# A change to a kernel

A Trainium2 kernel in raw Bass. Each change is traced through the code before it is run; then its result is given, and at the end why.

## The inputs

From the reference program:

~~~python
kernel_name = 'mk_gnn_preln_d4_gnn_r64_3d1b52'
~~~

The reference program's inputs, by name, type and shape:

~~~text
x: float32 [100000, 64]
src: int32 [50000]
dst: int32 [50000]
edge_attr_64: float32 [50000, 64]
L0_gnn_W3: float32 [128, 64]
L0_gnn_b3: float32 [128]
L0_gnn_W4: float32 [64, 128]
L0_gnn_b4: float32 [64]
L1_gnn_W: float32 [64, 64]
L1_gnn_b: float32 [64]
L1_gnn_eps: float32 []
L2_gnn_attn_w: float32 [1, 128]
L2_gnn_temp: float32 [9]
~~~

## The kernel

This version passes the check below. Parts that the changes do not touch are left out, as marked.

~~~python
_N, _E, _D = 100000, 50000, 64
def _build(nc, x, src, dst, edge_attr, W3, b3, W4, b4, W1, b1, eps, attn_w, temp, out):
    import math
    from contextlib import ExitStack
    import concourse.bass as bass
    from concourse import mybir
    f32, f16, i32 = mybir.dt.float32, mybir.dt.float16, mybir.dt.int32
    ALU = mybir.AluOpType
    ACT = mybir.ActivationFunctionType
    AXX = mybir.AxisListType.X
    ds = bass.ds
    P = 128
    N, E, D = _N, _E, _D
    HID = W3.shape[0]
    CH = 14
    NCH = 28
# ... lines 17 to 23 left out
    AW = D + 3
    REG = EP + 1
# ... lines 26 to 36 left out
    K2 = temp.shape[0] - 1
    K3 = 10
    logs = [math.log(2.0 + i) for i in range(1, K3 + 2)]
    mix = [v / sum(logs) for v in logs]
    ctx = ExitStack()
    with ctx:
        def sb(name, shape, dt=f32):
            return ctx.enter_context(nc.sbuf_tensor(name, shape, dt))
        def sem(name):
            return ctx.enter_context(nc.semaphore(name))
# ... lines 47 to 52 left out
        alt_d = dram("alt_d", [REG, AW])
        alt_e = dram("alt_e", [REG, D])
        even_d = dram("even_d", [REG, AW])
# ... lines 56 to 72 left out
        idxD = sb("idxD", [P, CH * K3], i32)
# ... lines 74 to 80 left out
        after = sb("after", [P, COLS])
# ... lines 82 to 104 left out
        shortI = sb("shortI", [1, 1], i32)
        allcT = sb("allcT", [P, P])
        c0T = sb("c0T", [P, P])
        noendT = sb("noendT", [1, P])
        ident = sb("ident", [P, P])
        w3 = sb("w3", [P, 2, D])
        w4 = sb("w4", [D, HID])
        w1 = sb("w1", [D, 2, D])
        w3T = sb("w3T", [P, HID])
        w4T = sb("w4T", [HID, D])
        w1T = sb("w1T", [P, D])
        w1Te = sb("w1Te", [P, D])
        b3c = sb("b3c", [HID, 1])
        b4b = sb("b4b", [P, D])
# ... lines 119 to 124 stand in the diff
        lneps = sb("lneps", [P, 1])
        zrow = sb("zrow", [1, AW])
        G = sb("G", [P, 2, CH, AW])
        idxs = sb("idxs", [P, 2, CH], i32)
        look = sb("look", [P, 2, CH])
        vals = sb("vals", [P, 2, CH])
        pair = sb("pair", [P, 2, CH, 2])
        xin = sb("xin", [P, 2, CH, D])
        own = xin
        SL = 2 * CH * D
        shared = sb("shared", [P, 2 * SL + 4 * P])
        assert CH * P == SL
        U = shared[0:HID, 0:SL].rearrange("p (h q n) -> p h q n", h=2, q=CH // 2)
        ea = shared[:, SL:2 * SL].rearrange("p (s j f) -> p s j f", s=2, j=CH)
        DT = shared[:, 2 * SL:2 * SL + 2 * P].rearrange("p (a b) -> p a b", a=2)
        ET = shared[:, 2 * SL + 2 * P:2 * SL + 4 * P].rearrange("p (a b) -> p a b", a=2)
        carry = sb("carry", [P, AW])
# ... lines 142 to 148 left out
        rowsD = sb("rowsD", [P, CH, AW])
        rowsE = sb("rowsE", [P, CH, D])
        hT = sb("hT", [P, CH // 2, P])
# ... lines 152 to 156 left out
        FR = sb("FR", [P, 2, AW])
        spare = sb("spare", [P, CH, D])
        tcar = sb("tcar", [P, AW])
# ... lines 160 to 170 left out
        mrep = sb("mrep", [P, AW])
        row = sb("row", [1, 2, P + 1])
        fm = sb("fm", [P, 8])
# ... lines 174 to 206 left out
        TR = ctx.enter_context(nc.psum_tensor("TR", [P, 1024], f32))
        HP = ctx.enter_context(nc.psum_tensor("HP", [P, 4, 512], f32))
        TR1 = ctx.enter_context(nc.psum_tensor("TR1", [P, 1024], f32))
        MI = HP[:, 3, :]
        HALF = LOB // 2
        HI = HP[:, 0:2, 0:HALF]
        iotas = sem("iotas")
        cleared = sem("cleared")
        loaded = sem("loaded")
        weightsT = sem("weightsT")
        wcopied = sem("wcopied")
        dve_step = sem("dve_step")
# ... lines 219 to 268 left out
        dif_ready = sem("dif_ready")
        exp_ready = sem("exp_ready")
# ... lines 271 to 275 left out
        conv_ready = sem("conv_ready")
# ... lines 277 to 293 left out
        staged_loaded = [sem("staged_loaded0"), sem("staged_loaded1")]
# ... lines 295 to 301 left out
        class Reached:
            def __init__(self, eng, name, start=0):
                self.eng, self.reg = eng, eng.alloc_register(name)
                eng.reg_mov(self.reg, start)
            def more(self, n):
                self.eng.reg_add(self.reg, self.reg, n)
                return self.reg
            def skip(self, n):
                self.eng.reg_add(self.reg, self.reg, n)
        FIRST = 1
        sp_waited, pool_waited, pe_waited = sem("sp_waited"), sem("pool_waited"), sem("pe_waited")
        def cols(t, c, n=CH):
            return t[:, ds(c * n, n)]
        def seats(table, first, c):
            return table[first:first + EP, :].rearrange("(p j) f -> p j f", p=P)[:, ds(c * CH, CH), :]
        def seat_rows(k, c):
            return seats(tab, SEAT0 + KINDS.index(k) % 2 * EP, c)
        def node_rows(k, first):
            rows = tab[ds(first * NK, NK * TILE), :].rearrange("(p j k) f -> p j k f", p=P, k=NK)
            return rows[:, :, KINDS.index(k), :]
        def nodes(table, first):
            return table[ds(first, TILE), :].rearrange("(p j) f -> p j f", p=P)
# ... lines 324 to 328 left out
        TR_OF = [TR, TR1]
        HALF_CH = CH // 2
        PIECES = [[(0, CH)], [(0, HALF_CH), (HALF_CH, CH)]]
        PARTS = [(0, 5), (5, 10), (10, CH)]
        SPLIT = NCH - K3
        EARLY = CH * SPLIT
        DEAD = CH * K3
        assert SPLIT % 2 == 0 and K3 % 2 == 0 and len(dead_rows) == K3
# ... lines 337 to 347 left out
        def staged_rows(k, c):
            at = KINDS.index(k) * D
            return staged[:, ds(c * CH, CH), at:at + D]
        LEVELS = 4
        DURING = [8, 4, 2, 1, 0, 2]
        PAIRS = NT // 2 - 1
        block = ctx.enter_context(nc.Block())
        @block.sync
        def _(sp):
            r_used = [Reached(sp, f"sp_used{s}", FIRST) for s in (0, 1)]
            r_xf = [Reached(sp, f"sp_xf{s}", FIRST) for s in (0, 1)]
            sp.dma_start(w3[:, 0, :], W3).then_inc(loaded, 16)
            sp.dma_start(w3[:, 1, :], W3).then_inc(loaded, 16)
            sp.dma_start(w4[:, :], W4).then_inc(loaded, 16)
            sp.dma_start(w1[:, 0, :], W1).then_inc(loaded, 16)
            sp.dma_start(w1[:, 1, :], W1).then_inc(loaded, 16)
            sp.dma_start(b3c[:, :], b3.unsqueeze(1)).then_inc(loaded, 16)
            for t, v in ((b4b, b4), (b1b, b1), (tempb, temp)):
# ... lines 366 to 371 stand in the diff
                sp.dma_start(t[0:B, :], v[sh:sh + B * COLS].rearrange("(p j) -> p j", j=COLS))\
                    .then_inc(loaded, 16)
                sp.dma_start(t[B:P, 0:LASTP - sh], v[B * COLS + sh:E].unsqueeze(0)).then_inc(loaded, 16)
            sp.dma_start(prev0[0:1, 1:COLS], dst[0:COLS - 1].unsqueeze(0)).then_inc(loaded, 16)
            sp.dma_start(prev0[1:B, :], dst[COLS - 1:B * COLS - 1].rearrange("(p j) -> p j", j=COLS))\
                .then_inc(loaded, 16)
            sp.dma_start(prev0[B:P, 0:LASTP + 1], dst[B * COLS - 1:E].unsqueeze(0)).then_inc(loaded, 16)
            sp.wait_ge(map_cleared, 1)
            sp.dma_start(seatmap.rearrange("(p j) f -> p (j f)", p=NHI), smap[0:NHI, :]).then_inc(map_init, 16)
            sp.wait_ge(zeros_ready, 1)
            for t, z in ((even_d, ZERO), (alt_d, ZERO), (even_e, ZERO), (alt_e, ZERO)):
                sp.dma_start(t[z:z + 1, :], zrow[:, 0:t.shape[1]]).then_inc(zeros_stored, 16)
            def load_tiles(first, last):
                with sp.Fori(first, last) as i:
# ... lines 386 to 402 left out
            def store_edges(c, s):
                sp.wait_ge(edges_gathered[s], r_eg[s].more(16 * CH))
                sp.sem_inc(sp_waited, 1)
                sp.dma_start(seats(attr, 0, c), edge_slot[s]).then_inc(edges_stored[s], 16)
# ... lines 407 to 425 left out
            def load_staged(k, c, s):
# ... lines 427 to 429 left out
                sp.dma_start(G[:, s, :, 0:D], staged_rows(k, c)).then_inc(staged_loaded[s], 16)
            for n, k in enumerate("abc"):
# ... lines 432 to 446 left out
                def load_own(c, s):
# ... lines 448 to 450 left out
                    sp.dma_start(own[:, s, :, :], seat_rows(k, c)).then_inc(own_loaded[s], 16)
                    if k == "c":
                        sp.dma_start(ea[:, s, :, :], seats(attr, 0, c)).then_inc(ea_loaded[s], 16)
                with sp.Fori(0, SPLIT // 2) as i:
                    for s in (0, 1):
                        load_own(2 * i + s, s)
                        r_raw[s].skip(16)
                sp.wait_ge(staged_ready, n + 1)
                with sp.Fori(0, K3 // 2) as i:
                    for s in (0, 1):
                        load_own(2 * i + (SPLIT + s), s)
                        load_staged(k, 2 * i + s, s)
            for s in (0, 1):
                r_used[s].skip(SPLIT // 2)
                r_raw[s].skip(16 * (SPLIT // 2))
            sp.wait_ge(staged_ready, 4)
            with sp.Fori(0, K3 // 2) as i:
                for s in (0, 1):
                    sp.wait_ge(used[s], r_used[s].reg)
# ... lines 470 to 475 stand in the diff
            for n in range(K3):
                sp.wait_ge(dead_ready, n + 1)
                sp.dma_start(seats(alt_e, 0, SPLIT + (n - 1) % K3), dead_rows[(n - 1) % K3]).then_inc(dead_stored, 16)
        @block.gpsimd
        def _(pool):
            r_step = Reached(pool, "pool_steps")
            r_used = [Reached(pool, f"pool_used{s}", FIRST) for s in (0, 1)]
            r_raw = [Reached(pool, f"pool_raw{s}", FIRST) for s in (0, 1)]
            r_lk = [Reached(pool, f"pool_lk{s}") for s in (0, 1)]
            r_seat = [Reached(pool, f"pool_seat{s}") for s in (0, 1)]
            r_fs2 = [Reached(pool, f"pool_found{s}") for s in (0, 1)]
            r_fg = Reached(pool, "pool_fg")
            r_fr = Reached(pool, "pool_fr")
# ... lines 489 to 493 left out
            def last_row(table):
                pool.reg_add(bound, zero, table.shape[0] - 1)
            def gather(to, table, index, s):
                pool.indirect_dma_start(to, None, table, bass.IndirectOffsetOnAxis(ap=index, axis=0),
                                        bounds_check=bound, oob_is_err=False).then_inc(s, 16)
            def scatter(table, index, frm, s):
                pool.indirect_dma_start(table, bass.IndirectOffsetOnAxis(ap=index, axis=0), frm, None,
# ... lines 501 to 602 left out
            def attr_rows(c, first):
# ... lines 604 to 607 left out
                for h in (0, 1):
                    if not first:
# ... lines 610 to 646 left out
            def edge_rows(c, s, first=False):
                if not first:
# ... lines 649 to 666 left out
            def refill(k):
                many = pool.value_load(againI[0:1, 1:2], min_val=0, max_val=1)
                with pool.If(many > 0):
                    with pool.Fori(0, K3) as c:
# ... lines 671 to 678 left out
                        pool.dma_start(staged_rows(k, c), spare[:, :, :]).then_inc(refilled, 16)
# ... lines 680 to 683 left out
            def tail_rows(first, n):
                last_row(edge_attr)
                for c in range(first, first + n):
# ... lines 687 to 693 left out
                    pool.dma_start(seats(attr, 0, c), ea[:, s, :, :]).then_inc(tail_stored[s], 16)
            def sweep(k):
                refill(k)
                with pool.Fori(0, SPLIT // 2) as i:
# ... lines 698 to 711 left out
                for s in (0, 1):
                    r_used[s].skip(K3 // 2)
                    r_raw[s].skip(16 * (K3 // 2))
            def narrow_sweep(table, k, W, done, rest, widths=WI):
                wide_to = pool.value_load(widths[0:1, ds(k, 1)], min_val=0, max_val=COLS)
                with pool.Fori(0, NCH // 2) as i:
                    with pool.If(i * (2 * CH) < wide_to):
                        for s in (0, 1):
# ... lines 720 to 731 left out
                            last_row(table)
                            for j in range(CH):
                                gather(G[:, s, j, 0:W], table, idxs[:, s, j:j + 1], rest if s == 1 and j >= HALF_CH else done[s])
            def front_sums(table, at, last, W):
# ... lines 736 to 738 left out
                last_row(table)
                gather(tcar[:, 0:W], table, fidx[:, last:last + 1], f_gathered)
                gather(FR[:, 0, 0:W], table, fidx[:, at:at + 1], f_gathered)
            def front_rows(table, col, frm, wait=True):
                pool.wait_ge(f_ready, r_fr.more(1))
                pool.sem_inc(pool_waited, 1)
                last_row(table)
                scatter(table, fidx[:, col:col + 1], frm, f_stored)
# ... lines 747 to 775 left out
            def attention_end(to):
                front_sums(to, F_SEAT, F_TSEAT, AW)
# ... lines 778 to 781 left out
            attention_end(alt_d)
            with pool.Fori(1, K2 // 2) as n:
                for table, to, k in ((alt_d, even_d, 2 * n), (even_d, alt_d, 2 * n + 1)):
                    narrow_sweep(table, k, AW, gathered, gathered_rest)
                    attention_end(to)
            narrow_sweep(alt_d, K2, AW, gathered, gathered_rest)
            attention_end(even_d)
# ... lines 789 to 793 left out
            r_es = Reached(pool, "pool_es", 16 * CH * K3)
# ... lines 795 to 801 left out
            def last_step(table, to, k):
                narrow_sweep(table, k, D, gathered3, gathered3_rest, WP)
                early_rows(0, CH - 4)
                pool.wait_ge(dead_stored, 16 * K3)
# ... lines 806 to 812 left out
            with pool.Fori(1, K3 // 2) as n:
                last_step(alt_e, even_e, 2 * n)
                last_step(even_e, alt_e, 2 * n + 1)
            last_step(alt_e, even_e, K3)
# ... lines 817 to 822 left out
            with pool.Fori(1, K3 + 1) as k:
# ... lines 824 to 836 left out
        def _(act):
# ... lines 838 to 842 left out
            r_dif = Reached(act, "act_dif")
# ... lines 844 to 847 left out
            def turn_copy(R, T=TR):
                q = R // 2
                for a, b in ((0, min(q, 4)), (4, q)):
                    if b > a:
                        act.wait_ge(rowsT_ready, r_rt.more(1))
                        last = nc.scalar.activation(hT[:, a:b, :].rearrange("p a b -> p (a b)"),
                                                    T[:, a * P:b * P], ACT.Copy)
                last.then_inc(rowsT_copied, 1)
            def hidden_relu(R):
                q = R // 2
                for g, (a, b) in enumerate(((0, min(q, 4)), (4, q))):
                    if b > a:
                        act.wait_ge(hid_ready, r_hid.more(1))
                        for h in (0, 1):
                            last = nc.scalar.activation(U[:, h, a:b, :].rearrange("p a b -> p (a b)"),
                                                        HP[:, 2 * h + g, 0:(b - a) * P], ACT.Relu,
                                                        bias=b3c[:, 0:1])
                last.then_inc(hid_copied, 1)
            def hidden(R):
                turn_copy(R)
# ... lines 868 to 871 left out
            def store_raw(to, s, W):
                act.wait_ge(raw_ready, r_raw.more(1))
                act.dma_start(to, G[:, s, :, 0:W]).then_inc(raw_stored[s], 16)
            def exps():
                act.wait_ge(dif_ready, r_dif.more(1))
                nc.scalar.activation(expd[:, :], dif[:, :], ACT.Exp).then_inc(exp_ready, 1)
# ... lines 878 to 891 left out
            for t, n in ((even_d, HALF_CH), (even_e, CH)):
# ... lines 893 to 897 left out
            r_conv = Reached(act, "act_conv")
            r_cc = Reached(act, "act_cc")
            def conv_rows(s):
                act.wait_ge(dense_stored["e"][s], r_be[s].reg)
                r_be[s].skip(16)
                act.wait_ge(conv_ready, r_conv.more(1))
                nc.scalar.activation(row_be[s][:, :, :].rearrange("p a b -> p (a b)"),
                                     TR_OF[s][:, 0:CH * D], ACT.Copy).then_inc(conv_copied, 1)
                act.wait_ge(conv_copied, r_cc.more(1))
            def store_a(s, first):
                store_rows(node_rows("a", first), row_ac[s][:, :, :], dense_stored["a"][s])
            def store_d(s, first):
                store_rows(node_rows("d", first), row_d[s][:, :, 0:D], dense_stored["d"][s])
            def rows_b(s, first):
                conv_rows(s)
                act.dma_start(node_rows("b", first), row_be[s][:, :, :]).then_inc(dense_stored["b"][s], 16)
            def store_e(s, first):
                act.wait_ge(rows_ready, r_rows.more(1))
                act.dma_start(nodes(out, first), xout[:, s, :, :]).then_inc(out_stored[s], 16)
                act.dma_start(node_rows("e", first), row_be[s][:, :, :]).then_inc(dense_stored["e"][s], 16)
            def rows_c(s, first):
                root(CH)
                store_rows(node_rows("c", first), row_ac[s][:, :, :], dense_stored["c"][s])
            def dense_half(s, now, before, o, other):
                root(CH)
                turn_copy(CH, TR_OF[o])
                r_conv.skip(1)
                store_a(s, now)
                if before is not None:
                    store_d(s, before)
                turn_copy(CH, TR_OF[s])
# ... lines 929 to 948 left out
            turn_copy(CH, TR_OF[1])
# ... lines 950 to 969 left out
            def raw_and_hidden(c, s, before=None):
                store_raw(seats(raw, 0, c), s, D)
                if before is not None:
                    store_rows(seat_rows("b", before), rowsB[:, :, :], stored["b"])
                turn_copy(CH, TR_OF[s])
# ... lines 975 to 982 left out
            with act.Fori(0, NCH // 2) as i:
                for s in (0, 1):
                    store_raw(seats(raw, 0, 2 * i + s), s, D)
# ... lines 986 to 988 left out
            def raw_and_turn(c, s):
                store_raw(seats(raw, 0, c), s, D)
                turn_copy(CH, TR_OF[s])
            def rows_of_d(c):
                root(CH)
                store_rows(seat_rows("d", c), rowsD[:, :, 0:D], stored["d"])
            raw_and_turn(0, 0)
            with act.Fori(0, NCH // 2 - 1) as i:
                raw_and_turn(2 * i + 1, 1)
                rows_of_d(2 * i)
                raw_and_turn(2 * i + 2, 0)
                rows_of_d(2 * i + 1)
            raw_and_turn(NCH - 1, 1)
            rows_of_d(NCH - 2)
# ... lines 1003 to 1023 stand in the diff
                    store_rows(seat_rows("e", 2 * i + s), row_be[s][:, :, :], seats_stored["e"][s])
            root(2)
            def step_e(table, first, k):
                wide_to = act.value_load(WP[0:1, ds(k, 1)], min_val=0, max_val=COLS)
                with act.Fori(0, NCH // 2) as i:
                    with act.If(i * (2 * CH) < wide_to):
                        for s in (0, 1):
                            store_raw(seats(table, first, 2 * i + s), s, D)
            with act.Fori(0, K3 // 2) as n:
                step_e(alt_e, 0, 2 * n + 1)
                step_e(even_e, 0, 2 * n + 2)
        @block.tensor
        def _(pe):
# ... lines 1037 to 1042 left out
            def turn(rows, R, T=TR):
                for q in range(R // 2):
                    last = nc.tensor.transpose(T[:, q * P:(q + 1) * P],
                                               rows[:, 2 * q:2 * q + 2, :].rearrange("p a b -> p (a b)"),
                                               ident[:, :])
                    if q == 3 or q == R // 2 - 1:
                        last.then_inc(rowsT_ready, 1)
                pe.wait_ge(rowsT_copied, r_rt.more(1))
                pe.sem_inc(pe_waited, 1)
            def hidden(rows, R, T=TR):
                turn(rows, R, T)
                q = R // 2
                for g, (a, b) in enumerate(((0, min(q, 4)), (4, q))):
                    if b > a:
                        for h in (0, 1):
                            last = nc.tensor.matmul(HP[:, 2 * h + g, 0:(b - a) * P],
                                                    w3T[h * D:(h + 1) * D, :],
                                                    hT[h * D:(h + 1) * D, a:b, :].rearrange("p a b -> p (a b)"),
                                                    start=True, stop=True)
                        last.then_inc(hid_ready, 1)
                pe.wait_ge(hid_copied, r_hid.more(1))
                pe.sem_inc(pe_waited, 1)
                for r in range(R):
                    last = nc.tensor.matmul(T[:, r * D:(r + 1) * D], U[:, r % 2, r // 2, :], w4T[:, :],
                                            start=True, stop=True)
                last.then_inc(conv_ready, 1)
            def linear(rows, R, T=TR, w=w1T):
                turn(rows, R, T)
                for r in range(R):
                    h = r % 2
                    at = h * 512 + r // 2 * D
                    last = nc.tensor.matmul(T[:, at:at + D], hT[h * D:(h + 1) * D, r // 2, :],
                                            w[h * D:(h + 1) * D, :], start=True, stop=True)
                last.then_inc(conv_ready, 1)
            def turn_one(to, frm, n):
                pe.wait_ge(to_turn, r_turn.more(1))
# ... lines 1079 to 1085 stand in the diff
                                ident[0:D, 0:D]).then_inc(weightsT, 1)
            for _ in range(2):
                turn_one(MI[:, 0:P], allcT[:, :], P)
            turn_one(MI[0:1, 0:P], noend[:, :], P)
            turn_one(MI[0:1, 0:P], fm[:, 0:1], P)
            turn_one(MI[:, 128:129], row[:, 1, 0:P], 1)
            def count_nodes(j, first, last):
                pe.wait_ge(hot_ready, r_hot.more(1))
                pe.sem_inc(pe_waited, 1)
                for h in (0, 1):
                    end = nc.tensor.matmul(HI[0:NHI, h, :], hot_hi[:, j % NHOT, 0:NHI],
                                           hot_lo[:, j % NHOT, h * HALF:(h + 1) * HALF],
                                           start=first, stop=last)
                end.then_inc(hot_used, 1)
# ... lines 1100 to 1107 left out
            def dense_products(s):
                pe.wait_ge(rows_ready, r_rows.more(1))
                pe.sem_inc(pe_waited, 1)
                hidden(row_ac[s], CH, TR_OF[s])
            def dense_linear(s):
                pe.wait_ge(rows_ready, r_rows.more(1))
                pe.sem_inc(pe_waited, 1)
                linear(row_ac[s], CH, TR_OF[s], w1Te)
# ... lines 1116 to 1130 left out
            with pe.Fori(0, NCH // 2):
                for s in (0, 1):
                    pe.wait_ge(mixed_ready, r_mix.more(1))
                    pe.sem_inc(pe_waited, 1)
                    hidden([agg, xm][s], CH, TR_OF[s])
            carry_turns(D)
            pe.wait_ge(mixed_ready, r_mix.more(1))
            pe.sem_inc(pe_waited, 1)
            hidden(agg, 2)
            carry_turns(D)
            with pe.Fori(0, NCH // 2):
                for s in (0, 1):
                    pe.wait_ge(mixed_ready, r_mix.more(1))
                    pe.sem_inc(pe_waited, 1)
                    linear([rowsA, rowsB][s], CH, TR_OF[s])
            carry_turns(D)
            pe.wait_ge(mixed_ready, r_mix.more(1))
            pe.sem_inc(pe_waited, 1)
            linear(agg, 2)
            def spread_turns():
# ... lines 1151 to 1156 stand in the diff
                turn_one(MI[0:AW, 0:P], tcar[:, :], P)
                turn_one(MI[:, 128:128 + AW], IT[0:AW, :], AW)
                spread_turns()
            with pe.Fori(0, K3):
                carry_turns(D)
        @block.vector
        def _(dve):
            v = nc.vector
            r_sd = Reached(dve, "dve_sd")
            r_exp = Reached(dve, "dve_exp")
            r_conv = Reached(dve, "dve_conv")
            r_turned = Reached(dve, "dve_turned")
            r_stored = {k: Reached(dve, f"dve_st_{k}", FIRST) for k in "bcd"}
            r_seats = {k: [Reached(dve, f"dve_seats_{k}{s}", FIRST) for s in (0, 1)] for k in "ae"}
# ... lines 1171 to 1173 left out
            r_staged = [Reached(dve, f"dve_staged{s}") for s in (0, 1)]
# ... lines 1175 to 1183 left out
            def nth():
                steps[0] += 1
                return steps[0]
# ... lines 1187 to 1200 left out
            v.memset(zrow[:, AW - 1:AW], 1.0).then_inc(dve_step, 1)
# ... lines 1202 to 1209 left out
            v.memset(rowsD[:, :, AW - 1:AW], 1.0)
            v.memset(row_d[1][:, :, D:D + 2], 0.0)
            v.memset(FR[:, :, :], 0.0)
            v.memset(X[:, FC + 1:XC, :], 0.0)
            v.memset(dinv[:, :], 0.0)
            v.memset(dnorm[:, :], 0.0)
            v.memset(WB[:, :], float(COLS))
            v.memset(tmpB[:, :], 0.0)
            v.memset(depth, 0.0)
            v.memset(got, 0.0)
            v.memset(offs[:, :], float(ZERO))
            v.memset(fm[:, :], 0.0).then_inc(dve_step, 1)
            dve.wait_ge(dve_step, nth())
            dve.wait_ge(iotas, 1)
# ... lines 1224 to 1230 stand in the diff
            v.tensor_scalar(eps1[:, :], eps1[:, :], 1.0, None, ALU.add).then_inc(dve_step, 1)
            dve.wait_ge(dve_step, nth())
            v.scalar_tensor_tensor(end0, goes0, float(BIG), dst0, ALU.mult, ALU.add).then_inc(dve_step, 1)
            dve.wait_ge(dve_step, nth())
            dve.sem_inc(ends_ready, 1)
            v.tensor_copy(c0[:, :], cont0[:, 0:1]).then_inc(dve_step, 1)
            dve.wait_ge(dve_step, nth())
            v.memset(cont0[:, 0:1], 0.0)
            v.tensor_tensor_scan(tmpA[:, :], goes0, tmpB[:, :], 1.0, ALU.mult, ALU.add)
            v.tensor_tensor_scan(after0[:, ::-1], goes0[:, ::-1], tmpB[:, ::-1], 1.0, ALU.mult, ALU.add).then_inc(dve_step, 1)
            dve.wait_ge(dve_step, nth())
            v.tensor_tensor(allc[:, :], tmpA[:, COLS - 2:COLS - 1], c0[:, :], ALU.mult)
            v.tensor_copy(noend[:, :], tmpA[:, COLS - 1:COLS])
            v.tensor_copy(hm[:, 0:1], c0[:, :])
# ... lines 1245 to 1279 left out
            v.tensor_copy(fm[:, 0:1], tmpA[:, COLS - 1:COLS]).then_inc(dve_step, 1)
# ... lines 1281 to 1326 left out
            def norm(xr, to, R):
                m_sum, m_dif, m2, var, sd, rs = (lnw[:, k, 0:R] for k in range(6))
                for r in range(R):
                    last = v.bn_stats(st[:, r, :], xr[:, r, :])
                last.then_inc(dve_step, 1)
# ... lines 1332 to 1341 left out
                for a0, a1 in (PARTS if R == CH else [(0, R)]):
# ... lines 1343 to 1350 left out
            def dots(to, R, which=(0, 1)):
                for k in which:
                    v.tensor_tensor(xm[:, 0:R, :], to[:, :, 0:D], flat_rows(attn[:, k * D:(k + 1) * D], R),
                                    ALU.mult).then_inc(dve_step, 1)
                    dve.wait_ge(dve_step, nth())
                    v.tensor_reduce(to[:, :, D + k:D + k + 1], xm[:, 0:R, :], AXX, ALU.add).then_inc(dve_step, 1)
                    dve.wait_ge(dve_step, nth())
            def attention_row(to, xr, R):
                dots(to, R, (1,))
# ... lines 1360 to 1375 left out
            def dense_c(s):
                xs = xin[:, s, :, :]
                r_conv.skip(1)
# ... lines 1379 to 1384 left out
            def dense_d(s):
                xs = xin[:, s, :, :]
                after_linear(xs, CH, TR_OF[s])
# ... lines 1388 to 1404 left out
            def after_linear(xr, R, T=TR):
# ... lines 1406 to 1408 left out
                dve.wait_ge(conv_ready, r_conv.more(1))
# ... lines 1410 to 1412 left out
                for a0, a1 in (PARTS if R == CH else [(0, R)]):
# ... lines 1414 to 1416 left out
            def stage_d(xr, R, ready, T=TR):
                after_linear(xr, R, T)
                dve.wait_ge(stored["d"], r_stored["d"].reg)
                if ready is rows_ready:
# ... lines 1421 to 1431 left out
            v.memset(row_d[1][:, :, AW - 1:AW], 1.0).then_inc(dve_step, 1)
# ... lines 1433 to 1541 left out
            v.tensor_copy(fm[:, 0:1], p512[:, :])
# ... lines 1543 to 1545 left out
            v.tensor_scalar(flags, pos, fm[:, 0:1], None, ALU.add).then_inc(dve_step, 1)
# ... lines 1547 to 1603 left out
            v.scalar_tensor_tensor(fm[:, 0:1], noend[:, :], -1.0, c0[:, :], ALU.mult, ALU.mult).then_inc(dve_step, 1)
            dve.wait_ge(dve_step, nth())
            v.tensor_tensor(tend[:, :], after[:, :], ends[:, :], ALU.mult)
            v.tensor_tensor(fm[:, 0:1], fm[:, 0:1], c0[:, :], ALU.add)
# ... lines 1608 to 1611 left out
            v.tensor_scalar(front[:, :], front[:, :], fm[:, 0:1], None, ALU.mult).then_inc(dve_step, 1)
# ... lines 1613 to 1736 left out
            for k in range(1, K3 + 1):
                v.memset(again[:, k:k + 1], float(COLS - k * CH if k > 1 else EARLY))
            v.memset(again[:, K3 + 1:16], float(COLS))
# ... lines 1740 to 1747 left out
            v.memset(turns[:, 1, 1:2], SPLIT // 2)
# ... lines 1749 to 1772 left out
            def sums(s, W, go, j0, j1):
                for j in range(j0, j1):
                    before = carry[:, 0:W] if j == j0 else G[:, s, j - 1, 0:W]
# ... lines 1776 to 1778 left out
                v.tensor_copy(carry[:, 0:W], G[:, s, j1 - 1, 0:W]).then_inc(dve_step, 1)
                dve.wait_ge(dve_step, nth())
            def chain(s, W, go, j0=0, j1=CH):
                for j in range(j0, j1):
# ... lines 1783 to 1786 left out
                if j1 == CH:
# ... lines 1788 to 1802 left out
            def stage_b(m, o, dv, R, ready, s=None):
                v.tensor_tensor(agg[:, 0:R, :], m, o, ALU.add).then_inc(dve_step, 1)
                dve.wait_ge(dve_step, nth())
                if s is not None:
# ... lines 1807 to 1811 left out
                if s is not None:
                    r_stored["b"].skip(16)
                dve.wait_ge(conv_ready, r_conv.more(1))
# ... lines 1815 to 1819 left out
            def rows_here(s, late):
                if late:
                    dve.wait_ge(staged_loaded[s], r_staged[s].more(16))
                else:
                    dve.wait_ge(gathered[s], r_gat[s].more(16 * CH))
            def sums_a(c, s, late):
# ... lines 1826 to 1828 left out
                rows_here(s, late)
                chain(s, D, chn[:, 2 * s, :])
                dve.wait_ge(own_loaded[s], r_own[s].more(16))
                v.tensor_tensor(mixed[s][:, :, :], G[:, s, :, 0:D], own[:, s, :, :], ALU.add).then_inc(dve_step, 1)
# ... lines 1833 to 1837 left out
            def rows_of_b(s):
                dve.wait_ge(stored["b"], r_stored["b"].reg)
                r_stored["b"].skip(16)
                dve.wait_ge(conv_ready, r_conv.more(1))
                v.tensor_tensor(rowsB[:, :, :], TR_OF[s][:, 0:CH * D].rearrange("p (a b) -> p a b", b=D),
# ... lines 1843 to 1847 left out
            with dve.Fori(0, SPLIT // 2 - 1) as i:
# ... lines 1849 to 1853 left out
            sums_a(SPLIT - 1, 1, False)
            rows_of_b(0)
            sums_a(SPLIT, 0, True)
            rows_of_b(1)
            with dve.Fori(SPLIT // 2, NCH // 2 - 1) as i:
# ... lines 1859 to 1872 left out
            def stage_c(m, o, dv, xr, R, ready, s=None):
                v.tensor_tensor(agg[:, 0:R, :], m, o, ALU.add).then_inc(dve_step, 1)
                dve.wait_ge(dve_step, nth())
                if s is not None:
                    dve.sem_inc(used[s], 1)
                parts = PARTS if R == CH else [(0, R)]
                for a0, a1 in parts:
# ... lines 1880 to 1882 left out
                for a0, a1 in parts:
# ... lines 1884 to 1886 left out
                for a0, a1 in parts:
# ... lines 1888 to 1891 left out
                if s is not None:
# ... lines 1893 to 1896 left out
            for first, last, late in ((0, SPLIT, False), (SPLIT, NCH, True)):
                with dve.Fori(first // 2, last // 2) as i:
                    fresh()
                    for s in (0, 1):
# ... lines 1901 to 1904 left out
                        rows_here(s, late)
                        chain(s, D, chn[:, 0, :])
                        dve.wait_ge(own_loaded[s], r_own[s].more(16))
                        stage_c(G[:, s, :, 0:D], own[:, s, :, :], chn[:, 1, :], xcols(c), CH,
# ... lines 1909 to 1916 left out
            def sums_c(c, s, late):
# ... lines 1918 to 1921 left out
                rows_here(s, late)
# ... lines 1923 to 1928 left out
                v.scalar_tensor_tensor(mixed_c[s][:, :, :], own[:, s, :, :], eps1[:, 0:1], g,
# ... lines 1930 to 1933 left out
            def rows_of_d(c, s):
                stage_d(xcols(c), CH, rows_ready, TR_OF[s])
# ... lines 1936 to 1939 left out
            with dve.Fori(0, SPLIT // 2 - 1) as i:
# ... lines 1941 to 1945 left out
            sums_c(SPLIT - 1, 1, False)
            rows_of_d(SPLIT - 2, 0)
            sums_c(SPLIT, 0, True)
            rows_of_d(SPLIT - 1, 1)
            with dve.Fori(SPLIT // 2, NCH // 2 - 1) as i:
# ... lines 1951 to 1965 left out
            v.tensor_copy(fm[:, 2:3], rowsD[:, 0, D + 1:D + 2]).then_inc(dve_step, 1)
            dve.wait_ge(dve_step, nth())
            def spread():
                v.copy_predicated(s2V[:, :], front[:, :].bitcast(i32),
                                  fm[:, 2:3].to_broadcast([P, COLS])).then_inc(dve_step, 1)
# ... lines 1971 to 1975 left out
                v.tensor_copy(fm[:, 0:1], s2E[:, 0:1]).then_inc(dve_step, 1)
# ... lines 1977 to 1985 left out
                v.tensor_copy(fm[:, 1:2], MI[:, 128:129]).then_inc(dve_step, 1)
                dve.wait_ge(dve_step, nth())
                v.scalar_tensor_tensor(s2E[:, :], after[:, :], fm[:, 1:2], s2E[:, :], ALU.mult, ALU.add).then_inc(dve_step, 1)
# ... lines 1989 to 1999 left out
            def step_d(k, first=False):
                v.tensor_copy(wcol[:, :], WB[:, ds(k, 1)])
                v.tensor_copy(wk[:, :], tempb[:, ds(k, 1)]).then_inc(dve_step, 1)
                dve.wait_ge(dve_step, nth())
                v.memset(ms[:, 0:1], NEG).then_inc(dve_step, 1)
                dve.wait_ge(dve_step, nth())
                begin()
                def attention_chunk(c, s, late=False):
                    g = G[:, s, :, :]
                    v.tensor_copy(chn[:, 0, :], cols(cont, c))
                    v.tensor_copy(chn[:, 1, :], cols(s2E, c))
                    v.tensor_copy(chn[:, 2, :], cols(pen, c)).then_inc(dve_step, 1)
                    dve.wait_ge(dve_step, nth())
# ... lines 2013 to 2031 stand in the diff
                    else:
                        v.reciprocal(r1, g[:, j0:j1, D + 2]).then_inc(dve_step, 1)
                        dve.wait_ge(dve_step, nth())
                        v.tensor_tensor(s1, g[:, j0:j1, D], r1, ALU.mult).then_inc(dve_step, 1)
                        dve.wait_ge(dve_step, nth())
                    v.tensor_tensor(e0, s1, chn[:, 1, j0:j1], ALU.add).then_inc(dve_step, 1)
                    dve.wait_ge(dve_step, nth())
                    v.scalar_tensor_tensor(e1, e0, LEAK, e0, ALU.mult, ALU.max).then_inc(dve_step, 1)
                    dve.wait_ge(dve_step, nth())
                    v.tensor_tensor_scan(ms[:, 1:n + 1], chn[:, 2, j0:j1], e1, ms[:, 0:1],
                                         ALU.add, ALU.max).then_inc(dve_step, 1)
                    dve.wait_ge(dve_step, nth())
                    v.tensor_tensor(dif[:, 0:n], ms[:, 0:n], ms[:, 1:n + 1], ALU.subtract)
                    v.tensor_tensor(dif[:, CH:CH + n], e1, ms[:, 1:n + 1], ALU.subtract).then_inc(dve_step, 1)
# ... lines 2046 to 2048 left out
                    dve.sem_inc(dif_ready, 1)
                    v.tensor_copy(mx[:, ds(c * CH + j0, n)], ms[:, 1:n + 1])
                    v.tensor_copy(ms[:, 0:1], ms[:, n:n + 1]).then_inc(dve_step, 1)
                    dve.wait_ge(dve_step, nth())
                    dve.wait_ge(exp_ready, r_exp.more(1))
                    v.tensor_tensor(a, expd[:, 0:n], chn[:, 0, j0:j1], ALU.mult)
                    if first:
# ... lines 2056 to 2059 left out
                    for a0, a1 in parts:
                        end = v.tensor_tensor(g[:, a0:a1, :], g[:, a0:a1, :], wide(p_all[:, a0:a1], AW), ALU.mult)
                    end.then_inc(dve_step, 1)
                    dve.wait_ge(dve_step, nth())
                    chain(s, AW, a_all, j0, j1)
                    v.reciprocal(rd, g[:, j0:j1, D + 2]).then_inc(dve_step, 1)
                    dve.wait_ge(dve_step, nth())
                    v.tensor_tensor(s2V[:, ds(c * CH + j0, n)], g[:, j0:j1, D + 1], rd, ALU.mult)
                    v.tensor_scalar(rw, rd, wk[:, 0:1], None, ALU.mult).then_inc(dve_step, 1)
                    dve.wait_ge(dve_step, nth())
                    for a0, a1 in parts:
# ... lines 2071 to 2073 left out
                    if j1 == CH:
                        dve.sem_inc(used[s], 1)
                    for a0, a1 in parts:
# ... lines 2077 to 2080 left out
                if first:
                    for start, stop, late in ((0, SPLIT, False), (SPLIT, NCH, True)):
                        with dve.Fori(start // 2, stop // 2) as i:
                            fresh()
                            for s in (0, 1):
                                attention_chunk(2 * i + s, s, late)
# ... lines 2087 to 2098 left out
                v.memset(MF[0:AW, 0:1], NEG)
                v.tensor_scalar(IT[0:AW, :], allcT[0:AW, :], -NEG, NEG, ALU.mult, ALU.add).then_inc(dve_step, 1)
                dve.wait_ge(dve_step, nth())
                at_one(fm[:, 3:4], tend, mx[:, :])
                v.tensor_copy(mrep[:, :], fm[:, 3:4].to_broadcast([P, AW])).then_inc(dve_step, 1)
                dve.wait_ge(dve_step, nth())
                to_pe()
                v.tensor_tensor_scan(MF[0:AW, 1:P + 1], IT[0:AW, :], MI[0:AW, 0:P], NEG,
                                     ALU.add, ALU.max).then_inc(dve_step, 1)
                dve.wait_ge(dve_step, nth())
                v.tensor_tensor(DT[0:AW, 0, :], MF[0:AW, 0:P], MF[0:AW, 1:P + 1], ALU.subtract)
                v.tensor_tensor(DT[0:AW, 1, :], MI[0:AW, 0:P], MF[0:AW, 1:P + 1], ALU.subtract).then_inc(dve_step, 1)
                dve.wait_ge(dve_step, nth())
                v.tensor_scalar(DT[0:AW, :, :], DT[0:AW, :, :], 0.0, None, ALU.min).then_inc(dve_step, 1)
                dve.wait_ge(dve_step, nth())
                dve.sem_inc(dif_ready, 1)
                v.tensor_scalar(IT[0:AW, :], c0T[0:AW, :], -NEG, NEG, ALU.mult, ALU.add)
                v.tensor_tensor(TF[0:AW, 0:P], MF[0:AW, 0:P], c0T[0:AW, :], ALU.mult).then_inc(dve_step, 1)
                dve.wait_ge(dve_step, nth())
                v.tensor_tensor(TF[0:AW, 0:P], TF[0:AW, 0:P], IT[0:AW, :], ALU.add).then_inc(dve_step, 1)
                dve.wait_ge(dve_step, nth())
                dve.sem_inc(to_turn, 1)
                at_front(fm[:, 0:1], mx[:, :])
                dve.wait_ge(turned, r_turned.more(1))
                v.tensor_copy(fm[:, 1:2], MI[:, 256:257]).then_inc(dve_step, 1)
# ... lines 2124 to 2126 left out
                v.tensor_tensor(fm[:, 3:4], fm[:, 0:1], fm[:, 1:2], ALU.max).then_inc(dve_step, 1)
                dve.wait_ge(dve_step, nth())
                v.tensor_scalar(fm[:, 4:6], fm[:, 0:2], fm[:, 3:4], None, ALU.subtract).then_inc(dve_step, 1)
                dve.wait_ge(dve_step, nth())
                dve.sem_inc(dif_ready, 1)
                dve.wait_ge(exp_ready, r_exp.more(1))
                v.memset(TF[0:AW, 0:1], 0.0)
                v.tensor_tensor(ET[0:AW, 0, :], ET[0:AW, 0, :], allcT[0:AW, :], ALU.mult).then_inc(dve_step, 1)
                dve.wait_ge(dve_step, nth())
                dve.wait_ge(turned, r_turned.more(1))
                v.tensor_tensor(ET[0:AW, 1, :], ET[0:AW, 1, :], MI[0:AW, 0:P], ALU.mult).then_inc(dve_step, 1)
                dve.wait_ge(dve_step, nth())
                v.tensor_tensor_scan(TF[0:AW, 1:P + 1], ET[0:AW, 0, :], ET[0:AW, 1, :], 0.0,
                                     ALU.mult, ALU.add).then_inc(dve_step, 1)
                dve.wait_ge(dve_step, nth())
                v.tensor_tensor(IT[0:AW, :], TF[0:AW, 0:P], c0T[0:AW, :], ALU.mult).then_inc(dve_step, 1)
                dve.wait_ge(dve_step, nth())
                dve.sem_inc(to_turn, 1)
                dve.wait_ge(exp_ready, r_exp.more(1))
                v.tensor_scalar(FR[:, 0, :], FR[:, 0, :], fm[:, 6:7], None, ALU.mult).then_inc(dve_step, 1)
                dve.wait_ge(dve_step, nth())
                dve.wait_ge(turned, r_turned.more(1))
                v.scalar_tensor_tensor(FR[:, 0, :], MI[:, 128:128 + AW], fm[:, 7:8], FR[:, 0, :],
# ... lines 2150 to 2152 left out
                v.reciprocal(fm[:, 4:5], FR[:, 0, D + 2:D + 3]).then_inc(dve_step, 1)
                dve.wait_ge(dve_step, nth())
                v.tensor_tensor(fm[:, 2:3], fm[:, 4:5], FR[:, 0, D + 1:D + 2], ALU.mult).then_inc(dve_step, 1)
                dve.wait_ge(dve_step, nth())
                v.tensor_tensor(fm[:, 4:5], fm[:, 4:5], wk[:, :], ALU.mult).then_inc(dve_step, 1)
                dve.wait_ge(dve_step, nth())
                v.scalar_tensor_tensor(X[:, FC, :], FR[:, 0, 0:D], fm[:, 4:5], X[:, FC, :],
# ... lines 2160 to 2165 left out
            step_d(1, True)
            begin()
            with dve.Fori(2, K2 + 1) as k:
                fresh()
                step_d(k)
# ... lines 2171 to 2190 left out
            def last_chunk(c, s):
# ... lines 2192 to 2196 left out
                for j0, j1 in PIECES[s]:
                    parts = PARTS if s == 0 else [(j0, j1)]
                    if j0 == 0:
                        dve.wait_ge(gathered3[s], r_gat3[s].more(16 * j1))
                    else:
                        dve.wait_ge(gathered3_rest, r_rest3.more(16 * (j1 - j0)))
                    for a0, a1 in parts:
# ... lines 2204 to 2206 left out
                    sums(s, D, chn[:, 0, :], j0, j1)
                    for a0, a1 in parts:
# ... lines 2209 to 2211 left out
                    if j1 == CH:
                        dve.sem_inc(raw_ready, 1)
                    for a0, a1 in parts:
# ... lines 2215 to 2220 left out
            def dead_chunk(n):
                r = dead_rows[n]
                at = EARLY + n * CH
                for a0, a1 in PARTS:
# ... lines 2225 to 2234 left out
                for a0, a1 in PARTS:
# ... lines 2236 to 2238 left out
            def carried(n):
                r = dead_rows[n]
                at = EARLY + n * CH
                t = TR_OF[n % 2][:, 0:CH * D].rearrange("p (j f) -> p j f", f=D)
# ... lines 2243 to 2247 left out
            def dead_out(n):
                at = EARLY + n * CH
                for a0, a1 in PARTS:
# ... lines 2251 to 2254 left out
            def head():
# ... lines 2256 to 2262 left out
                dve.wait_ge(dead_gathered, 16 * K3)
                dead_chunk(0)
                for i in range(SPLIT // 2):
# ... lines 2266 to 2275 left out
                carried(K3 - 1)
                dead_out(K3 - 1)
                early_copy(1)
                for n in range(K3 - 1):
                    carried(n)
            def step_e(k):
# ... lines 2282 to 2286 left out
                with dve.Fori(0, NCH // 2) as i:
                    with dve.If(i * (2 * CH) + todo > COLS - 2 * CH):
                        fresh()
                        dve.wait_ge(dead_stored, 16 * K3)
# ... lines 2291 to 2303 left out
                for n in range(K3 - 1):
# ... lines 2305 to 2310 left out
            with dve.Fori(1, K3 + 1) as k:
# ... lines 2312 to 2333 left out
~~~

## The check

Each version is built for the chip and then run in the instruction-level simulator with its race detector on. The run must end, and the outputs must be finite and agree with the reference within bounds. A version can fail by a data race, a semaphore race, a deadlock, NaN or inf, wrong values, a read of memory that it has not written, or a refusal by the build. The simulator fills memory that was never written with NaN and refuses most reads of bytes that still belong to an earlier tile. The race detector takes semaphore waits and drains, with what follows from them, as order. Queue order serves between TensorE's matmuls and transposes, except in the row-tile case below; on another engine it does not order a compute instruction's write after an earlier compute instruction's read, whatever the distance. It also counts as data races, when nothing orders them, two engines on one PSUM bank and 32-partition quadrant, reads included; two matmuls from different row tiles of one tiling mode into one bank and quadrant; and two Pool instructions in which different Q7 cores both read or both write the same 16 partitions, the cores being counted from each operand's start partition. A wait on an engine's compute instruction covers its earlier compute instructions. Most reads of SBUF or PSUM bytes last written under another tensor's name are refused, padding included.

## Change 1, to the kernel above

~~~diff
--- before.py
+++ after.py
@@ -119,6 +119,7 @@
         b1b = sb("b1b", [P, D])
         eps1 = sb("eps1", [P, 1])
         attn = sb("attn", [P, 2 * D])
+        attnT = sb("attnT", [P, 2])
         tempb = sb("tempb", [P, K2 + 1])
         mixb = sb("mixb", [P, K3 + 1])
         wk = sb("wk", [P, 1])
@@ -366,6 +367,10 @@
                 sp.dma_start(t[:, :], v.unsqueeze(0).to_broadcast([P, t.shape[1]])).then_inc(loaded, 16)
             sp.dma_start(eps1[:, :], eps.unsqueeze(0).to_broadcast([P, 1])).then_inc(loaded, 16)
             sp.dma_start(attn[:, :], attn_w.to_broadcast([P, 2 * D])).then_inc(loaded, 16)
+            for h in (0, 1):
+                for k in (0, 1):
+                    sp.dma_start(attnT[h * D:(h + 1) * D, k:k + 1],
+                                 attn_w[:, k * D:(k + 1) * D].rearrange("o f -> f o")).then_inc(loaded, 16)
             sp.wait_ge(cleared, 1)
             B = P - 1
             for t, v, sh in ((dst0, dst, 0), (next0, dst, 1), (src0, src, 0)):
@@ -470,6 +475,7 @@
                     sp.sem_inc(sp_waited, 1)
                     r_used[s].skip(1)
                     load_staged("d", 2 * i + s, s)
+                    sp.dma_start(own[:, s, :, :], staged_rows("d", 2 * i + s)).then_inc(staged_loaded[s], 16)
             sp.wait_ge(step_done, K2 + 1)
             for n in range(K3):
                 sp.dma_start(dead_rows[n], staged_rows("e", n)).then_inc(dead_gathered, 16)
@@ -1003,21 +1009,38 @@
             rows_of_d(NCH - 1)
             turn_copy(2)
             root(2)
-            def step_d(table, first, k):
+            def raw_chunk(table, c, s, then=None):
+                for _ in PIECES[s]:
+                    exps()
+                if then is not None:
+                    turn_copy(CH, TR_OF[then])
+                store_raw(seats(table, 0, c), s, AW)
+            def step_end():
+                act.wait_ge(dif_ready, r_dif.more(1))
+                nc.scalar.activation(ET[0:AW, :, :], DT[0:AW, :, :], ACT.Exp).then_inc(exp_ready, 1)
+                act.wait_ge(dif_ready, r_dif.more(1))
+                nc.scalar.activation(fm[:, 6:8], fm[:, 4:6], ACT.Exp).then_inc(exp_ready, 1)
+            def step_d(table, k):
                 wide_to = act.value_load(WI[0:1, ds(k, 1)], min_val=0, max_val=COLS)
                 with act.Fori(0, NCH // 2) as i:
                     with act.If(i * (2 * CH) < wide_to):
                         for s in (0, 1):
-                            for _ in PIECES[s]:
-                                exps()
-                            store_raw(seats(table, first, 2 * i + s), s, AW)
-                act.wait_ge(dif_ready, r_dif.more(1))
-                nc.scalar.activation(ET[0:AW, :, :], DT[0:AW, :, :], ACT.Exp).then_inc(exp_ready, 1)
-                act.wait_ge(dif_ready, r_dif.more(1))
-                nc.scalar.activation(fm[:, 6:8], fm[:, 4:6], ACT.Exp).then_inc(exp_ready, 1)
-            with act.Fori(0, K2 // 2) as n:
-                step_d(alt_d, 0, 2 * n + 1)
-                step_d(even_d, 0, 2 * n + 2)
+                            raw_chunk(table, 2 * i + s, s)
+                step_end()
+            with act.Fori(0, SPLIT // 2) as i:
+                for s in (0, 1):
+                    raw_chunk(alt_d, 2 * i + s, s)
+            turn_copy(CH, TR_OF[0])
+            with act.Fori(SPLIT // 2, NCH // 2 - 1) as i:
+                for s in (0, 1):
+                    raw_chunk(alt_d, 2 * i + s, s, 1 - s)
+            raw_chunk(alt_d, NCH - 2, 0, 1)
+            raw_chunk(alt_d, NCH - 1, 1)
+            step_end()
+            with act.Fori(1, K2 // 2) as n:
+                step_d(even_d, 2 * n)
+                step_d(alt_d, 2 * n + 1)
+            step_d(even_d, K2)
             with act.Fori(0, NCH // 2) as i:
                 for s in (0, 1):
                     root(CH)
@@ -1079,7 +1102,7 @@
                 pe.sem_inc(pe_waited, 1)
                 nc.tensor.transpose(to, frm, ident[0:n, 0:n]).then_inc(turned, 1)
             pe.wait_ge(iotas, 1)
-            pe.wait_ge(loaded, 16 * 20)
+            pe.wait_ge(loaded, 16 * 24)
             nc.tensor.transpose(TR[:, 0:P], w3[:, :, :].rearrange("p a b -> p (a b)"), ident[:, :])
             nc.tensor.transpose(TR[:, P:P + D], w4[:, :], ident[0:D, 0:D])
             nc.tensor.transpose(TR[:, 2 * P:2 * P + D], w1[:, :, :].rearrange("p a b -> p (a b)"),
@@ -1151,6 +1174,17 @@
                 turn_one(MI[0:1, 0:P], fm[:, 0:1], P)
                 turn_one(MI[:, 128:129], row[:, 1, 0:P], 1)
             spread_turns()
+            r_staged = [Reached(pe, f"pe_staged{s}", 16 * 3 * (K3 // 2)) for s in (0, 1)]
+            with pe.Fori(0, K3 // 2):
+                for s in (0, 1):
+                    pe.wait_ge(staged_loaded[s], r_staged[s].more(32))
+                    pe.sem_inc(pe_waited, 1)
+                    turn(own[:, s, :, :], CH, TR_OF[s])
+                    for r in range(CH):
+                        h = r % 2
+                        last = nc.tensor.matmul(HP[:, 2 * s + h, r // 2 * 2:r // 2 * 2 + 2], hT[h * D:(h + 1) * D, r // 2, :],
+                                                attnT[h * D:(h + 1) * D, :], start=True, stop=True)
+                    last.then_inc(conv_ready, 1)
             with pe.Fori(0, K2):
                 turn_one(MI[0:AW, 0:P], mrep[:, :], P)
                 turn_one(MI[:, 256:256 + AW], TF[0:AW, 0:P], AW)
@@ -1224,7 +1258,7 @@
             v.tensor_copy(smap, iotaN).then_inc(dve_step, 1)
             dve.wait_ge(dve_step, nth())
             dve.sem_inc(map_cleared, 1)
-            dve.wait_ge(loaded, 16 * 20)
+            dve.wait_ge(loaded, 16 * 24)
             v.tensor_tensor(cont0, dst0, prev0, ALU.is_equal)
             v.tensor_tensor(goes0, dst0, next0, ALU.is_equal)
             v.tensor_scalar(place0, placeI, float(N), None, ALU.add)
@@ -2013,19 +2047,25 @@
                     for j0, j1 in PIECES[s]:
                         if late:
                             if j0 == 0:
-                                rows_here(s, late)
+                                dve.wait_ge(staged_loaded[s], r_staged[s].more(32))
                         elif j0 == 0:
                             dve.wait_ge(gathered[s], r_gat[s].more(16 * j1))
                         else:
                             dve.wait_ge(gathered_rest, r_rest.more(16 * (j1 - j0)))
-                        attention_piece(c, s, j0, j1, PARTS if s == 0 else [(j0, j1)])
-                def attention_piece(c, s, j0, j1, parts):
+                        attention_piece(c, s, j0, j1, PARTS if s == 0 else [(j0, j1)], late)
+                def attention_piece(c, s, j0, j1, parts, late):
                     n = j1 - j0
                     g = G[:, s, :, :]
                     r1, s1, e0, e1, a, p, rd, rw = (sm[:, k, j0:j1] for k in range(8))
                     p_all, a_all, rw_all = sm[:, 5, :], sm[:, 4, :], sm[:, 7, :]
                     if first:
-                        dots(g[:, j0:j1, :], n)
+                        if not late:
+                            dots(g[:, j0:j1, :], n)
+                        elif j0 == 0:
+                            dve.wait_ge(conv_ready, r_conv.more(1))
+                            two = HP[:, 2 * s:2 * s + 2, 0:CH].rearrange("p h (q k) -> p q h k", k=2)
+                            v.tensor_copy(g[:, :, D:D + 2].rearrange("p (q h) k -> p q h k", h=2), two).then_inc(dve_step, 1)
+                            dve.wait_ge(dve_step, nth())
                         v.memset(g[:, j0:j1, D + 2:D + 3], 1.0)
                         v.tensor_copy(s1, g[:, j0:j1, D]).then_inc(dve_step, 1)
                         dve.wait_ge(dve_step, nth())
~~~

### Trace

1. Hunks in order.
 - SBUF: new `attnT` [P, 2] f32, 8 bytes a partition.
 - SP start: four DMAs of `attn_w` halves into `attnT`, on `loaded`.
 - SP, kind "d" late loop: a second DMA per chunk, `staged_rows("d", ..)` into `own[:, s]`, also on `staged_loaded[s]`.
 - ACT: the first attention step is unrolled out of `step_d`, with `turn_copy` calls added in the late part; the table order is rewritten.
 - PE: `loaded` wait 20 to 24; a new loop of 10 turns and 14 small matmuls each, into HP banks 2s and 2s+1, then `conv_ready`.
 - DVE: `loaded` wait to 24; late wait 16 to 32; late `dots` replaced by a copy from HP into `g[:, :, D:D+2]`.

2. `loaded` count. Before: w3 twice, w4, w1 twice, b3c = 6; three broadcasts = 9; eps1, attn = 11; three tensors with two DMAs each = 17; prev0 three = 20. Four more give 24, and both printed waits say `16 * 24`. `attnT` is fully written: h gives partitions 0:64 and 64:128, k gives columns 0 and 1. The source is `[64, 1]` after `"o f -> f o"`, the same shape of transfer as `b3.unsqueeze(1)` into `b3c`. PE waits for 24 before its first instruction, so the bytes are there before the first matmul.

3. `staged_loaded` values. Kinds a, b, c load 5 chunks per slot at 16: 240. PE starts its register at `16 * 3 * (K3 // 2)` = 240. Trip 0 waits 272, trip 2 waits 336, trip 4 waits 400. DVE's `r_staged` has taken 15 steps of 16 = 240 through `rows_here`, then `more(32)` gives 272 up to 400. SP adds 32 per chunk and slot. Can a partial sum of two DMAs in flight satisfy 272? No: 32 above 240 is the whole of both, and the next pair is issued only after `used[s]`. Slot 1 has two pieces, but only `j0 == 0` waits. Counts agree.

4. Is `own[:, s]` overwritten while still read? Chunk 20's DMA follows `sp.wait_ge(used[0], ...)`, which needs DVE to have ended chunk 18. DVE ended chunk 18 after `dve.wait_ge(conv_ready, ...)`, incremented by PE's last matmul, behind the transposes that read own. For chunk 18 itself, the wait covers chunk 16 of kind d, long after DVE's kind c reads of own. Later loads into `dead_rows`, whatever they alias, follow `step_done` K2 + 1. Whether some left-out d-phase line uses xin as scratch cannot be seen.

5. ACT order against PE and DVE. Trips 0 to 8: chunks 0 to 17, no turns. Then `turn_copy(CH, TR_OF[0])` for chunk 18. Trip i=9: chunk 18 then turn 19 in TR1; chunk 19 then turn 20 in TR. Trip 12: chunk 25 then turn 26. Then chunk 26 with turn 27, then chunk 27. Turns: 1 + 8 + 1 = 10, and PE runs 5*2 = 10 with the same alternation. Each turn raises `rowsT_ready` at q=3 and q=6, and `turn_copy(14)` waits twice.

6. Can this cycle? DVE on chunk 19 needs `conv_ready` for 19, hence ACT's turn 19, placed after `exps` of 18, which DVE signals in the middle of chunk 18 without needing 19. Turn 19 needs SP's load of 19, which needs `used[1]` of chunk 17 and, if the left-out lines of `load_staged` wait for it, the raw store of 17; ACT issues that before turn 18. Turn 20 needs `used[0]` of 18 and the raw store of 18; ACT issues `store_raw` of 18 before `exps` of 19 and turn 20. The last store, chunk 27, has no turn before it. `exps` counts stay one for slot 0 and two for slot 1, as in DVE's pieces. No cycle.

7. Step tables. Before, odd k stored to alt_d and even k to even_d, for k = 1 to K2. Now: k=1 alt_d, then pairs even_d 2n and alt_d 2n+1 for n from 1 below K2//2, then even_d K2: the same K2 steps, matching the Pool's sequence. The first step loses its `If`, but DVE's first branch runs all NCH chunks unconditionally, so `raw_ready` and `dif_ready` match.

8. PE products. `turn` gives hT partition h*64+f, block q = row 2q+h. Each matmul has K=64, M=128, N=2, with `hT` and `attnT` both starting at h*64. Output: bank 2s+h, columns 2q and 2q+1. Two row tiles into one bank? h=0 always goes to bank 2s and h=1 to 2s+1, so never within this loop. Against earlier uses (`hidden` wrote bank 1 from row tile 0 and bank 2 from row tile 64), waits on `hid_copied` and this loop's own waits lie between. `start=True` clears bits of the bank and leaves data, as the Trainium skill's PSUM page says; nothing accumulates here, so columns of earlier r survive.

9. DVE copy. `HP[:, 2s:2s+2, 0:CH]` with k=2 gives q=7 and order q, h, k; the target `(q h)` with h=2 gives row 2q+h. Column k meets `attn_w` half k, the same as `dots` writing at D + k. All 14 rows are copied at j0=0, so slot 1's second piece finds them ready. The operand has partition plus three dimensions, within the 4-D layout, and a VectorE f32 read of PSUM is allowed. `then_inc` is followed by `nth()` before s1 reads column D.

10. Bank conflicts. MI is HP bank 3, also written for s=1. Does DVE still read `MI[:, 128:129]` for the spread when PE writes chunk 19? PE reaches it only after `staged_loaded[1]`, behind `used[1]` of chunk 17, behind DVE's spread. While DVE copies banks 2s and 2s+1, PE can be at most in the next chunk: TR of the other slot and the other HP pair. Chunk c+2's matmuls wait for `used[s]`, after the copy. The first `turn_one(MI..., mrep)` waits for DVE's `to_turn`, after all copies. ACT reads only TR or TR1, and PE waits `rowsT_copied` before reusing them.

11. hT and G. ACT writes hT for chunk c+1 after `rowsT_ready` from transposes that follow chunk c's matmuls; a wait on one PE instruction covers the earlier ones, so the readers are done. DVE's write to `g[:, :, D:D+2]` follows the same late wait as `dots` did, now for 32, which includes the G load.

12. `r_conv` on DVE. One increment per late chunk on PE, one `more(1)` per late chunk on DVE; earlier uses end with the matching pair of `linear(agg, 2)` and `after_linear`. Parts of the earlier counting are left out, but the change adds equally on both sides.

13. Weighing. No fault was met. The riskiest new access is PE's write of HP bank 3, shared with MI, beside DVE's reads; it is closed by `pe.wait_ge(staged_loaded[s], r_staged[s].more(32))`, which chains to `used[s]`. The remaining doubt is a left-out alias of xin or hT in the attention phase. The forecast is a pass.

Verdict before the run: it passes the check (chance of passing: 84 in 100).

### Result

The version passed the check. It also gave the right result on a Trainium2 chip.

## Why change 1 passed

A near version failed with a data race:

~~~text
PsumBankConflict: PSUM bank conflict (core 0): PE WRITE(HP) and the earlier PE WRITE(HP) both use PSUM bank 2, partitions 0-31, and nothing orders them: the earlier instruction is PE instruction #4680 and engine PE is only synchronized with PE instructions through #4679. PSUM collision: two Tensor Engine matmuls from different row tiles (stationary operands at SBUF partitions 0 and 64, tiling mode 64x128) write the same PSUM bank quadrant (partitions 0-127 and 0-127) without ordering. The PE array runs different row tiles of one tiling mode concurrently; on trn2 this is NRT error 1004 (PSUM_COLLISION) at 4 or more fp32 columns per matmul and silently wrong sums at 1-2 columns.
[cut]
~~~

From that version to this one:

~~~diff
--- before.py
+++ after.py
@@ -1183,5 +1183,5 @@
                     for r in range(CH):
                         h = r % 2
-                        last = nc.tensor.matmul(HP[:, s, 2 * r:2 * r + 2], hT[h * D:(h + 1) * D, r // 2, :],
+                        last = nc.tensor.matmul(HP[:, 2 * s + h, r // 2 * 2:r // 2 * 2 + 2], hT[h * D:(h + 1) * D, r // 2, :],
                                                 attnT[h * D:(h + 1) * D, :], start=True, stop=True)
                     last.then_inc(conv_ready, 1)
@@ -2064,5 +2064,6 @@
                         elif j0 == 0:
                             dve.wait_ge(conv_ready, r_conv.more(1))
-                            v.tensor_copy(g[:, :, D:D + 2], HP[:, s, 0:2 * CH].rearrange("p (j k) -> p j k", k=2)).then_inc(dve_step, 1)
+                            two = HP[:, 2 * s:2 * s + 2, 0:CH].rearrange("p h (q k) -> p q h k", k=2)
+                            v.tensor_copy(g[:, :, D:D + 2].rearrange("p (q h) k -> p q h k", h=2), two).then_inc(dve_step, 1)
                             dve.wait_ge(dve_step, nth())
                         v.memset(g[:, j0:j1, D + 2:D + 3], 1.0)
~~~

The easiest place to break was the row-tile placement of the new products. Row `r` takes `h = r % 2`, so `hT[h * D:(h + 1) * D, r // 2, :]` starts at SBUF partition 0 or 64, and neighbouring matmuls sit in different row tiles with no wait between them. The version stays right through `HP[:, 2 * s + h, r // 2 * 2:r // 2 * 2 + 2]`: tile 0 writes only HP banks 0 and 2, tile 64 only banks 1 and 3.

The near version wrote `HP[:, s, 2 * r:2 * r + 2]`, so both tiles shared one bank. Its message names PSUM bank 2. TR takes two banks before HP, so that is HP bank 0, slot s = 0; the pair is likely `r = 0` and `r = 1`. Disjoint columns do not help.

The deciding rule, in the message and the check and also in the Trainium skill's PSUM page, is that different row tiles of one tiling mode may not write one bank and quadrant unordered. Queue order does not serve. At two columns per matmul, both give silently wrong sums on the chip; no chip result of the near version is shown.

The DVE copy follows the new layout: `"p h (q k) -> p q h k"` lands in row 2q + h.

The trace in hindsight. The forecast was right. Step 8 decided it, with "h=0 always goes to bank 2s and h=1 to 2s+1", and it also covered the change of tile in HP banks 1 and 2 after `hidden`. Recounted: 20 + 4 = 24 loads; 3 × 5 × 16 = 240, then 272 to 400; 1 + 8 + 1 = 10 turns against 5 × 2 on PE. The result settles the open doubts for the simulator: an alias of `xin` or `hT`, the raw-store wait in `load_staged` (step 6), the place of DVE's spread (step 10) and the earlier `conv_ready` counts (step 12). Those four rested partly on left-out lines. Step 13 ranked the MI bank as riskiest, while the near run shows the row-tile placement was the sharper edge.

To carry over. When K = 64 matmuls alternate between stationary operands at partitions 0 and 64, check that each row tile writes its own PSUM bank, since disjoint columns and queue order do not separate them; then check that the evacuating copy restores the row order.
